# A change to a kernel

A Trainium2 kernel in raw Bass. Each change is traced through the code before it is run; then its result is given, and at the end why.

## The inputs

From the reference program:

~~~python
kernel_name = 'mk_xattn_ffn_d1_seqx_r4_0b0915'
~~~

The reference program's inputs, by name, type and shape:

~~~text
x: float32 [16, 128, 256]
ctx_1024: float32 [16, 128, 256]
L0_xattn_Wq: float32 [256, 256]
L0_xattn_bq: float32 [256]
L0_xattn_Wk: float32 [256, 256]
L0_xattn_bk: float32 [256]
L0_xattn_Wv: float32 [256, 256]
L0_xattn_bv: float32 [256]
L0_xattn_Wp: float32 [256, 256]
L0_xattn_bp: float32 [256]
L0_ffn_w_fc: float32 [1024, 256]
L0_ffn_b_fc: float32 [1024]
L0_ffn_w_proj: float32 [256, 1024]
L0_ffn_b_proj: float32 [256]
~~~

## The kernel

This version passes the check below. Parts that the changes do not touch are left out, as marked.

~~~python
from contextlib import ExitStack
import concourse.bass as bass
from concourse import mybir
B, S, E = 16, 128, 256
NH, HD = 16, 16
HID, BLK, MBITS = 1024, 32, 3
P = 128
RPH = S // NH
NJ = E // HD
NPAIR = B // 2
PT = 2 * S
KC = E // P
EPS = 1e-5
BIG = 1e30
SCALE = HD ** -0.5
TINY = 2.0 ** -126
MAGIC = 1.5 * 2.0 ** (23 - MBITS)
NG, NM = 4, 4
NW = 4
def build_program(nc, x, ctx, Wq, bq, Wk, bk, Wv, bv, Wp, bp, w_fc, b_fc, w_proj, b_proj, out):
    f32, bf16, i32 = mybir.dt.float32, mybir.dt.bfloat16, mybir.dt.int32
    ALU, ACT, AX = mybir.AluOpType, mybir.ActivationFunctionType, mybir.AxisListType
    x_v = x.rearrange("b s e -> s b e")
    ctx_v = ctx.rearrange("b s e -> s b e")
    out_v = out.rearrange("b s e -> s b e")
    es = ExitStack()
    with es:
        def sb(name, shape, dt=f32):
            return es.enter_context(nc.sbuf_tensor(name, shape, dt))
        def sem(name):
            return es.enter_context(nc.semaphore(name))
        ident_f = sb("ident_f", [P, P])
        ident_b = sb("ident_b", [P, P], bf16)
        ones_b = sb("ones_b", [65, P], bf16)
        mask_q = sb("mask_q", [P, 2, P], bf16)
        col_i = sb("col_i", [P, P], i32)
        col_f = sb("col_f", [P, P])
        colt_i = sb("colt_i", [P, P], i32)
        colt_f = sb("colt_f", [P, P])
        row_i = sb("row_i", [P, 1], i32)
        row_lo = sb("row_lo", [P, 1], i32)
        row_hi = sb("row_hi", [P, 1], i32)
        row_f = sb("row_f", [P, 1])
        rlo_f = sb("rlo_f", [P, 1])
        rhi_f = sb("rhi_f", [P, 1])
        rowt_f = sb("rowt_f", [P, 1])
        neg_half = sb("neg_half", [P, 2])
        tick = sb("tick", [P, 1])
        wT = sb("wT", [P, 3, KC, KC, P])
        wpT = sb("wpT", [P, KC, E])
        bias = sb("bias", [P, 3, KC])
        bias_q = sb("bias_q", [P, KC])
        BP, BF, BO, BN = 0, E, E + HID, 2 * E + HID
        b_rows = sb("b_rows", [BN // P, P])
        b_rest = sb("b_rest", [BN // P, P])
        b_part = [sb(f"b_part{n}", [BN // P, P], bf16) for n in range(3)]
        bpart = sb("bpart", [65, BN], bf16)
        fc_rows = sb("fc_rows", [P, HID // P, E])
        pj_rows = sb("pj_rows", [P, KC, HID])
# ... lines 60 to 66 left out
        X = sb("X", [P, B, E])
        XQ = sb("XQ", [P, B, E], bf16)
# ... lines 69 to 77 left out
        QS = [sb(f"QS{n}", [P, NJ // KC * P]) for n in range(2)]
        KS = [sb(f"KS{n}", [P, NJ // KC * P]) for n in range(2)]
        QC = [sb(f"QC{n}", [P, 2 * NM, P]) for n in range(2)]
        VS = [sb(f"VS{n}", [P, NJ // KC * P // 2]) for n in range(2)]
# ... lines 82 to 85 left out
        negm = sb("negm", [P, 4, 2, 2])
        prob = sb("prob", [P, 4, 2, 2, P])
# ... lines 88 to 108 left out
        h_amax = sb("h_amax", [P, HID // BLK])
        h_exp = sb("h_exp", [P, HID // BLK])
        h_mag = [sb(f"h_mag{n}", [P, HID // BLK]) for n in range(2)]
        hqT = [sb(f"hqT{n}", [P, HID // P, P], bf16) for n in range(2)]
        res = [m[:, 0:E] for m in full[0:2]]
        s_banks = es.enter_context(nc.psum_tensor("s_banks", [P, NG, 512], f32))
        bank = [s_banks[:, n, :] for n in range(NG)]
        bank += [es.enter_context(nc.psum_tensor(f"bank{n}", [P, 512], f32)) for n in range(4, 8)]
        t_bank, work0, work1, out_b = bank[4:8]
        down_b, exp_b = bank[6], bank[7]
        names = """x0_in x1_in x_in c0_in c1_in wq_in wk_in wv_in wp_in bias_in brow_in fc_in pj_in
            iota v1_set qs_set warm perm_set row_cast col_cast row_bits wT_in wT_out wp_permuted b_parts b_moved ones_set
            bn1 ag1 eps1 pow1 xn_ready tx_done tx_copied tc_done tc_copied
            proj_done proj_copied q_stacked k_stacked v_stacked q_apart bias_scaled
            s_done max_done exp_done pt_done pt_copied av_done v_done v_copied
            o_copied o_moved lden_done rden_done newton onrm_done y_done y_copied
            bn2 ag2 eps2 pow2 xn2_done amax2 exp2 mag2 round2 xq_done
            w_amax_done w_exp_done w_mag_done w_round fc_ready wtr_done wtr_copied
            tq_done tq_copied f1_done gelu_done h_amax_done h_exp_done h_mag_done h_round hq_done
            th_done th_copied f2_done f2_copied res_done stored0 stored1""".split()
        sm = {n: sem(n) for n in names}
        def quant_exp(eng, dst, src):
            return eng.tensor_scalar(dst.bitcast(i32), src.bitcast(i32), 0x7F800000, None, ALU.bitwise_and)
        def quant_mag(eng, dst, src):
            return eng.tensor_scalar(dst, src, TINY, MAGIC, ALU.max, ALU.mult)
        LAST_OUT = 5
        def hid_b(par):
            return s_banks[:, 2 * par:2 * par + 2, :]
        def apart():
            nc.vector.memset(tick[:, :], 0.0)
        def blocks(ap):
            return ap.rearrange("p (k b) -> p k b", b=BLK)
        def spread(ap, n):
            return ap.unsqueeze(2).to_broadcast([P, n, BLK])
        def v_heads(m):
            return slice(m, m + NM * (P - 1) + 1, NM)
        def y_bank(p):
            return out_b if p == NPAIR - 1 else work1 if p > NPAIR - 4 else work0
        def c_bank(p):
            return out_b if p == 0 else work1
        def x_bank(p):
            return t_bank if p == 0 else work1
        def proj_bank(p, t):
            return work0 if p else (work0, work1, out_b)[t]
        def weight_bank(n):
            return work1 if n == 1 else work0
        def q_bank(t):
            return work0[:, t * P:(t + 1) * P] if t < 2 else t_bank[:, 0:P]
        def pt_bank(k):
            return t_bank
        block = es.enter_context(nc.Block())
        def steps(eng, step):
            for i in range(NPAIR):
                step(i, i % 2, i == 0, i == NPAIR - 1)
        def ahead(i):
            return type(i) is not int or i < NPAIR - 2
        def tiles(eng, tile):
            for t in range(B):
                tile(t, t % 2, t == 0, t == B - 1)
        @block.sync
        def _(sp):
# ... lines 170 to 173 left out
            with nc.allow_non_contiguous_dma(reason="biases, one element per partition"):
                for t, bb in enumerate((bk, bq, bv)):
                    for c in range(KC):
                        sp.dma_start(bias[:, t, c:c + 1],
                                     bb.rearrange("(j c d o) -> c d j o", c=KC, d=HD, o=1)[c]).then_inc(sm["bias_in"], 16)
            sp.dma_start(wp_rows[:, :, :], Wp.rearrange("(a p) e -> p a e", p=P)).then_inc(sm["wp_in"], 16)
            for bb, at, w in ((bp, BP, E), (b_fc, BF, HID), (b_proj, BO, E)):
                sp.dma_start(b_rows[at // P:(at + w) // P, :], bb.rearrange("(r n) -> r n", n=P)).then_inc(sm["brow_in"], 16)
            def stack_rows(p, par, t):
                to, arrived = ((KS, sm["k_stacked"]), (QS, sm["q_stacked"]))[t]
                sp.wait_ge(sm["proj_copied"], 3 * p + t + 1)
                for g in range(NG):
                    if p or t == 0 or g == NG - 1:
                        sp.dma_start(to[par][32 * g:32 * g + HD, :], full[t][:, g * P:(g + 1) * P])\
                          .then_inc(arrived, 16)
            def stack_values(p, par):
                sp.wait_ge(sm["proj_copied"], 3 * p + 3)
                for n in range(2 * NG):
                    sp.dma_start(VS[par][HD * n:HD * n + HD, :], full[2][:, n * 64:(n + 1) * 64])\
                      .then_inc(sm["v_stacked"], 16)
            def load_ctx(p, par):
                sp.wait_ge(sm["tc_done"], p + 1)
                sp.dma_start(cbuf[par][:, :, :], ctx_v[:, bass.ds(2 * p + 4, 2), :]).then_inc(sm[f"c{par}_in"], 16)
            stack_rows(0, 0, 0)
            sp.wait_ge(sm["qs_set"], 2)
            stack_rows(0, 0, 1)
            stack_values(0, 0)
            load_ctx(0, 0)
            load_ctx(1, 1)
            sp.wait_ge(sm["ones_set"], 3)
            sp.wait_ge(sm["b_parts"], 4)
            for n in range(3):
                sp.dma_start(bpart[32 * n:32 * n + 1, :], b_part[n][:, :]).then_inc(sm["b_moved"], 16)
            sp.dma_start(fc_rows[:, :, :], w_fc.rearrange("(a p) e -> p a e", p=P)).then_inc(sm["fc_in"], 16)
            sp.dma_start(pj_rows[:, :, :], w_proj.rearrange("(a p) e -> p a e", p=P)).then_inc(sm["pj_in"], 16)
            def move_out(p):
                sp.wait_ge(sm["o_copied"], 2 * p + 2)
                if p:
                    sp.wait_ge(sm["onrm_done"], p)
                for g in range(NG):
                    for n in range(2):
                        lo = 32 * g + HD * n
                        sp.dma_start(oden[n][:, g, :, :, :].rearrange("p c b x -> p (c b x)"),
                                     oT[lo:lo + HD, :, :, :, :].rearrange("p j b k r -> p (j b k r)"))\
                          .then_inc(sm["o_moved"], 16)
            def step(i, par, first, last):
                if not last:
                    if not first:
                        sp.wait_ge(sm["s_done"], NW * i)
                    stack_rows(i + 1, 1 - par, 0)
                if not first:
                    move_out(i - 1)
                if not last:
                    if not first:
                        sp.wait_ge(sm["q_apart"], i)
                    stack_rows(i + 1, 1 - par, 1)
                    if not first:
                        sp.wait_ge(sm["v_done"], i)
                    stack_values(i + 1, 1 - par)
                if i < NPAIR - 4:
# ... lines 234 to 237 left out
            def tile(t, par, first, last):
                sp.wait_ge(sm["res_done"], t + 1)
                sp.dma_start(out_v[:, bass.ds(t, 1), :], res[par]).then_inc(sm[f"stored{par}"], 16)
            tiles(sp, tile)
            for par in range(2):
                sp.wait_ge(sm[f"stored{par}"], 8 * B)
        @block.scalar
        def _(act):
# ... lines 246 to 248 left out
            act.dma_start(cbuf[1][:, :, :], ctx_v[:, 2:4, :]).then_inc(sm["c1_in"], 16)
            def copy_proj(p, t):
                act.wait_ge(sm["proj_done"], 3 * p + t + 1)
                if type(p) is not int or p:
                    stacked, n_dma = ((sm["k_stacked"], NG), (sm["q_stacked"], NG), (sm["v_stacked"], 2 * NG))[t]
                    act.wait_ge(stacked, 16 * n_dma * p)
                for c in range(KC):
                    src = proj_bank(p, t)[:, c * PT:(c + 1) * PT]
                    if t < 2:
                        ins = nc.scalar.activation(
                            full[t][:, :].rearrange("p (g n c r) -> p c g n r", g=NG, n=2 * NM, c=KC)[:, c],
                            src.rearrange("p (g n r) -> p g n r", g=NG, n=2 * NM), ACT.Identity,
                            bias=(bias_q[:, c:c + 1] if t else bias[:, t, c:c + 1]), scale=(SCALE if t else 1.0))
                    else:
                        for b in range(2):
                            ins = nc.scalar.activation(
                                full[t][:, :].rearrange("p (g b c r m) -> p b c g r m", g=NG, b=2, c=KC,
                                                        r=RPH)[:, b, c],
                                src.rearrange("p (g b m r) -> p b g r m", g=NG, r=RPH, b=2)[:, b],
                                ACT.Identity, bias=bias[:, t, c:c + 1])
                ins.then_inc(sm["proj_copied"], 1)
            def copy_tx(p):
                act.wait_ge(sm["tx_done"], p + 1)
                if p:
                    act.wait_ge(sm["proj_done"], 3 * p - 1)
                nc.scalar.copy(xnT[:, :, :].rearrange("p k t -> p (k t)"), x_bank(p)[:, :]).then_inc(sm["tx_copied"], 1)
            def copy_tc(p):
                act.wait_ge(sm["tc_done"], p + 1)
                if p:
                    act.wait_ge(sm["proj_done"], 3 * p)
                nc.scalar.copy(cT[:, :, :].rearrange("p k t -> p (k t)"), c_bank(p)[:, :]).then_inc(sm["tc_copied"], 1)
            def copy_v(i, par):
                act.wait_ge(sm["v_done"], i + 1)
                if i > 1:
                    act.wait_ge(sm["av_done"], NW * (i - 1))
                nc.scalar.copy(V1[par][:, :, :, :, 0:HD].rearrange("p m g b d -> p (m g b) d"),
                              work1[:, :].rearrange("p (h d) -> p h d", d=HD)).then_inc(sm["v_copied"], 1)
            nc.scalar.preload_act_table_set("natural_log_exp_and_others")
            def copy_wT(n):
                act.wait_ge(sm["wT_in"], n + 1)
                nc.scalar.copy(wT[:, n, :, :, :].rearrange("p k c m -> p (k c m)"), bank[n][:, :])\
                    .then_inc(sm["wT_out"], 1)
# ... lines 291 to 295 left out
            act.wait_ge(sm["bias_in"], 16 * 6)
            copy_proj(0, 0)
            copy_wT(2)
            act.wait_ge(sm["bias_scaled"], 1)
            copy_proj(0, 1)
            act.wait_ge(sm["proj_copied"], 2)
            act.wait_ge(sm["qs_set"], 1)
            for g in range(NG - 1):
                act.dma_start(QS[0][32 * g:32 * g + HD, :], full[1][:, g * P:(g + 1) * P]).then_inc(sm["q_stacked"], 16)
            copy_proj(0, 2)
            copy_tc(1)
            def exps(k):
                act.wait_ge(sm["max_done"], k + 1)
                if k >= 4:
                    act.wait_ge(sm["pt_done"], k - 3)
                for u in range(2):
                    for s in range(2):
                        ins = nc.scalar.activation(prob[:, k % 4, u, s, :],
                                                   s_banks[:, 2 * (k % 2) + u, s * P:(s + 1) * P],
                                                   ACT.Exp, bias=negm[:, k % 4, u, s:s + 1])
                ins.then_inc(sm["exp_done"], 1)
            def invert(p):
                act.wait_ge(sm["o_moved"], 128 * p + 128)
                if p:
                    act.wait_ge(sm["onrm_done"], p)
                nc.scalar.activation(lden[:, :], oden[1][:, :, :, :, :].rearrange("p g c b t -> p (g c b t)"),
                                     ACT.Ln).then_inc(sm["lden_done"], 1)
                act.wait_ge(sm["lden_done"], p + 1)
                nc.scalar.activation(rden[:, :], lden[:, :], ACT.Exp, scale=-1.0).then_inc(sm["rden_done"], 1)
            def copy_tq(t, par):
                act.wait_ge(sm["tq_done"], t + 1)
                if t == 0:
                    act.wait_ge(sm["tq_done"], 2)
                if t >= 2:
                    act.wait_ge(sm["f1_done"], 2 * t - 2)
                nc.scalar.copy(xqT[par][:, :, :].rearrange("p k t -> p (k t)"),
                              q_bank(t).bitcast(bf16)).then_inc(sm["tq_copied"], 1)
            def copy_weights(n):
                act.wait_ge(sm["wtr_done"], n + 1)
                dst = wfcT if n < 2 else wpjT
                d = dst[:, :, :].rearrange("p a e -> p (a e)")[:, (n % 2) * HID:(n % 2 + 1) * HID]
                nc.scalar.copy(d, weight_bank(n)[:, :].bitcast(bf16)).then_inc(sm["wtr_copied"], 1)
            def copy_out(i, b):
                act.wait_ge(sm["av_done"], NW * i + 2 * b + 2)
                if b == 0:
                    act.wait_ge(sm["o_moved"], 128 * i)
                nc.scalar.copy(oT[:, :, b, :, :],
                               out_b[:, :].rearrange("p (k j r) -> p j k r", j=NJ, r=RPH))\
                    .then_inc(sm["o_copied"], 1)
# ... lines 345 to 382 left out
            def gelu(t, par):
                for n in range(2):
                    act.wait_ge(sm["f1_done"], 2 * t + n + 1)
                    nc.scalar.activation(bank[2 * par + n][:, :], bank[2 * par + n][:, :],
                                         ACT.Gelu).then_inc(sm["gelu_done"], 1)
            gelu(0, 0)
            copy_out(NPAIR - 1, 1)
            def copy_th(t, par):
                act.wait_ge(sm["th_done"], t + 1)
                if t >= 2:
                    act.wait_ge(sm["f2_done"], t - 1)
                nc.scalar.copy(hqT[par][:, :, :].rearrange("p a t -> p (a t)"),
                               bank[5][:, :].bitcast(bf16)).then_inc(sm["th_copied"], 1)
            def tile(t, par, first, last):
                if not last:
                    gelu(t + 1, 1 - par)
                if t < B - 2:
                    copy_tq(t + 2, par)
                if t >= 2:
                    copy_rows(t - 2, par)
                if not first:
                    copy_th(t - 1, 1 - par)
            def copy_rows(t, par):
                act.wait_ge(sm["f2_done"], t + 1)
                if t >= 2:
                    act.wait_ge(sm[f"stored{par}"], 8 * (t - par))
                nc.scalar.copy(res[par], down_b[:, 0:E]).then_inc(sm["f2_copied"], 1)
# ... lines 410 to 412 left out
            copy_rows(B - 1, 1)
        @block.gpsimd
        def _(pool):
            nc.gpsimd.iota(col_i[:, :], pattern=[[1, P]], base=0, channel_multiplier=0).then_inc(sm["iota"], 1)
            nc.gpsimd.iota(colt_i[:, :], pattern=[[1, NJ], [NJ, RPH]], base=0, channel_multiplier=0).then_inc(sm["iota"], 1)
            nc.gpsimd.iota(row_i[:, :], pattern=[[0, 1]], base=0, channel_multiplier=1).then_inc(sm["iota"], 1)
            nc.gpsimd.memset(neg_half[:, :], -0.5).then_inc(sm["ones_set"], 1)
            nc.gpsimd.memset(ones_b[:, :], 1.0).then_inc(sm["ones_set"], 1)
            def power1(p):
                pool.wait_ge(sm["eps1"], p + 1)
                nc.gpsimd.tensor_tensor(rs1[:, :], ve1[:, :], neg_half[:, :], ALU.pow).then_inc(sm["pow1"], 1)
            def power2(p):
                pool.wait_ge(sm["eps2"], p + 1)
                nc.gpsimd.tensor_tensor(rs2[:, :], ve2[:, :], neg_half[:, :], ALU.pow).then_inc(sm["pow2"], 1)
            def round_rows(p):
                pool.wait_ge(sm["round2"], p + 1)
                nc.gpsimd.tensor_tensor(XQ[:, bass.ds(2 * p, 2), :].rearrange("p b (k c) -> p (b k) c", c=BLK),
                                        blocks(xr2[:, :, :].rearrange("p b e -> p (b e)")),
                                        spread(x_mag[:, :], 2 * E // BLK), ALU.subtract).then_inc(sm["xq_done"], 1)
            pool.wait_ge(sm["ones_set"], 1)
            power1(0)
            pool.wait_ge(sm["xn_ready"], 2)
            for n in range(2):
                nc.gpsimd.memset(QS[n][:, :], 0.0).then_inc(sm["qs_set"], 1)
            nc.gpsimd.memset(bpart[:, :], 0.0).then_inc(sm["ones_set"], 1)
            for n in range(2):
                nc.gpsimd.memset(V1[n][:, :, :, :, HD:2 * HD], 1.0).then_inc(sm["v1_set"], 1)
            power1(1)
            def queries_apart(p, par):
                pool.wait_ge(sm["q_stacked"], 16 * NG * (p + 1))
                if p > 1:
                    pool.wait_ge(sm["s_done"], NW * (p - 1))
                nc.gpsimd.tensor_copy(QC[par][:, :, :].rearrange("p n (j w) -> p n j w", j=NJ // KC),
                                      QS[par][:, :].rearrange("p (j n w) -> p n j w", j=NJ // KC, n=2 * NM))\
                    .then_inc(sm["q_apart"], 1)
            by_group = [m.rearrange("p (g n t) -> p g n t", g=NG, n=2 * KC)
                        for m in (oden[0][:, :, :, :, :].rearrange("p g c b t -> p (g c b t)"),
                                  oden[1][:, :, :, :, :].rearrange("p g c b t -> p (g c b t)"), rden[:, :])]
            def by_token(ap):
                return ap.rearrange("p (n g t) -> p g n t", g=NG, n=2 * KC)
            def normalise(p):
                pool.wait_ge(sm["rden_done"], p + 1)
                nc.gpsimd.tensor_tensor(by_token(off1[:, :]), by_group[1], by_group[2], ALU.mult)\
                    .then_inc(sm["newton"], 1)
                nc.gpsimd.tensor_tensor(by_token(nout[:, :]), by_group[0], by_group[2], ALU.mult)\
                    .then_inc(sm["newton"], 1)
                pool.wait_ge(sm["newton"], 3 * p + 1)
                nc.gpsimd.tensor_scalar(off2[:, :], off1[:, :], -1.0, 2.0, ALU.mult, ALU.add)\
                    .then_inc(sm["newton"], 1)
                pool.wait_ge(sm["newton"], 3 * p + 3)
                if p:
                    pool.wait_ge(sm["y_done"], p)
                nc.gpsimd.tensor_tensor(onrm[:, :, :, :].rearrange("p c b t -> p (c b t)"), off2[:, :],
                                        nout[:, :], ALU.mult).then_inc(sm["onrm_done"], 1)
            def step(i, par, first, last):
                if i > 1:
# ... lines 469 to 486 left out
            def round_weights(u):
                n, q = divmod(u, 4)
                rows, dst = ((fc_rows, fc_q), (pj_rows, pj_q))[n]
                nb = HID * KC // BLK // 4
                some = slice(q * nb * BLK, (q + 1) * nb * BLK)
                flat = blocks(rows[:, :, :].rearrange("p a e -> p (a e)")[:, some])
                mag = spread(w_mag[n][:, q * nb:(q + 1) * nb], nb)
                pool.wait_ge(sm["w_mag_done"], u + 1)
                nc.gpsimd.tensor_tensor(flat, flat, mag, ALU.add).then_inc(sm["w_round"], 1)
                pool.wait_ge(sm["w_round"], u + 1)
                nc.gpsimd.tensor_tensor(blocks(dst[:, :, :].rearrange("p a e -> p (a e)")[:, some]), flat, mag,
                                        ALU.subtract).then_inc(sm["fc_ready"], 1)
# ... lines 499 to 518 left out
            def add_res(t, par):
                pool.wait_ge(sm["f2_copied"], t + 1)
                nc.gpsimd.tensor_tensor(res[par], res[par], X[:, bass.ds(t, 1), :].rearrange("p o e -> p (o e)"),
                                        ALU.add).then_inc(sm["res_done"], 1)
            tiles(pool, tile)
            add_res(B - 2, 0)
            add_res(B - 1, 1)
        @block.vector
        def _(dve):
            V = nc.vector
            dve.wait_ge(sm["iota"], 3)
            V.tensor_copy(col_f[:, :], col_i[:, :]).then_inc(sm["col_cast"], 1)
            V.tensor_copy(colt_f[:, :], colt_i[:, :]).then_inc(sm["col_cast"], 1)
            V.tensor_copy(row_f[:, :], row_i[:, :]).then_inc(sm["row_cast"], 1)
            V.tensor_scalar(row_lo[:, :], row_i[:, :], RPH - 1, 4, ALU.bitwise_and,
                            ALU.logical_shift_left).then_inc(sm["row_bits"], 1)
            V.tensor_scalar(row_hi[:, :], row_i[:, :], 3, None, ALU.logical_shift_right).then_inc(sm["row_bits"], 1)
            dve.wait_ge(sm["row_bits"], 2)
            V.tensor_copy(rlo_f[:, :], row_lo[:, :]).then_inc(sm["row_cast"], 1)
            V.tensor_copy(rhi_f[:, :], row_hi[:, :]).then_inc(sm["row_cast"], 1)
            dve.wait_ge(sm["row_cast"], 3)
            V.tensor_tensor(rowt_f[:, :], rlo_f[:, :], rhi_f[:, :], ALU.add).then_inc(sm["row_cast"], 1)
            dve.wait_ge(sm["col_cast"], 2)
            V.tensor_scalar(ident_f[:, :], col_f[:, :], row_f[:, :], None, ALU.is_equal).then_inc(sm["perm_set"], 1)
            def stats1(p):
                if type(p) is int and p == 0:
                    dve.wait_ge(sm["x0_in"], 16)
                elif type(p) is int and p == 1:
                    dve.wait_ge(sm["x1_in"], 16)
                else:
                    dve.wait_ge(sm["x_in"], 16)
                for b in range(2):
                    V.bn_stats(st1[:, b, :], X[:, bass.ds(2 * p + b, 1), :].rearrange("p o e -> p (o e)"))\
                        .then_inc(sm["bn1"], 1)
                dve.wait_ge(sm["bn1"], 2 * p + 2)
                apart()
                for b in range(2):
                    V.bn_aggr(mv1[:, b, :], st1[:, b, :]).then_inc(sm["ag1"], 1)
                dve.wait_ge(sm["ag1"], 2 * p + 2)
                V.tensor_scalar(ve1[:, :], mv1[:, :, 1], EPS, None, ALU.add).then_inc(sm["eps1"], 1)
            def norm1(p):
                dve.wait_ge(sm["pow1"], p + 1)
                if type(p) is not int or p:
                    dve.wait_ge(sm["tx_done"], p)
                for b in range(2):
                    V.tensor_scalar(xn[:, b, :], X[:, bass.ds(2 * p + b, 1), :].rearrange("p o e -> p (o e)"),
                                    mv1[:, b, 0:1], rs1[:, b:b + 1], ALU.subtract, ALU.mult)\
                        .then_inc(sm["xn_ready"], 1)
            stats1(0)
            norm1(0)
            V.tensor_scalar(ident_b[:, :], col_f[:, :], row_f[:, :], None, ALU.is_equal).then_inc(sm["ones_set"], 1)
            dve.wait_ge(sm["row_cast"], 4)
            for g in range(2):
                V.tensor_scalar(mask_q[:, g, :], colt_f[:, :], rowt_f[:, :], -BIG, ALU.is_gt, ALU.mult)\
                    .then_inc(sm["ones_set"], 1)
            dve.wait_ge(sm["bias_in"], 16 * 6)
            V.tensor_scalar(bias_q[:, :], bias[:, 1, :], SCALE, None, ALU.mult).then_inc(sm["bias_scaled"], 1)
            stats1(1)
            norm1(1)
            dve.wait_ge(sm["brow_in"], 48)
            V.tensor_copy(b_part[0][:, :], b_rows[:, :]).then_inc(sm["b_parts"], 1)
            dve.wait_ge(sm["b_parts"], 1)
            V.tensor_tensor(b_rest[:, :], b_rows[:, :], b_part[0][:, :], ALU.subtract).then_inc(sm["b_parts"], 1)
            V.tensor_tensor(b_part[1][:, :], b_rows[:, :], b_part[0][:, :], ALU.subtract).then_inc(sm["b_parts"], 1)
            dve.wait_ge(sm["b_parts"], 3)
            V.tensor_tensor(b_part[2][:, :], b_rest[:, :], b_part[1][:, :], ALU.subtract).then_inc(sm["b_parts"], 1)
            dve.wait_ge(sm["wp_in"], 16)
            for a in range(KC):
                V.tensor_copy(wp_perm[:, a, :, :].rearrange("p c (d j) -> p c d j", d=HD),
                              wp_rows[:, a, :].rearrange("p (j c d) -> p c d j", c=KC, d=HD))\
                    .then_inc(sm["wp_permuted"], 1)
            dve.wait_ge(sm["wT_in"], 4)
            V.tensor_copy(wpT[:, :, :].rearrange("p c f -> p (c f)"), bank[3][:, :]).then_inc(sm["wT_out"], 1)
            dve.wait_ge(sm["q_stacked"], 16 * NG)
            V.tensor_copy(QC[0][:, :, :].rearrange("p n (j w) -> p n j w", j=NJ // KC),
                          QS[0][:, :].rearrange("p (j n w) -> p n j w", j=NJ // KC, n=2 * NM)).then_inc(sm["q_apart"], 1)
            def maxes(k):
                dve.wait_ge(sm["s_done"], k // 2 + 1)
                V.tensor_reduce(negm[:, k % 4, :, :],
                                s_banks[:, 2 * (k % 2):2 * (k % 2) + 2, 0:2 * P].rearrange("p u (s t) -> p u s t", s=2),
                                axis=AX.X, op=ALU.max, negate=True).then_inc(sm["max_done"], 1)
            def copy_pt(k):
                dve.wait_ge(sm["pt_done"], k + 1)
                if k >= 4:
                    dve.wait_ge(sm["av_done"], k // 2 - 1)
                V.tensor_copy(probT[:, k % 4, :, :, :].rearrange("p u s t -> p (u s t)"), pt_bank(k)[:, :])\
                    .then_inc(sm["pt_copied"], 1)
            by_group = [m.rearrange("p (g n t) -> p g n t", g=NG, n=2 * KC)
                        for m in (oden[0][:, :, :, :, :].rearrange("p g c b t -> p (g c b t)"),
                                  oden[1][:, :, :, :, :].rearrange("p g c b t -> p (g c b t)"), rden[:, :])]
            def by_token(ap):
                return ap.rearrange("p (n g t) -> p g n t", g=NG, n=2 * KC)
            def normalise_last():
                dve.wait_ge(sm["o_moved"], 128 * NPAIR)
                V.reciprocal(rden[:, :], oden[1][:, :, :, :, :].rearrange("p g c b t -> p (g c b t)"))\
                    .then_inc(sm["newton"], 1)
                dve.wait_ge(sm["newton"], 3 * NPAIR - 2)
                dve.wait_ge(sm["y_done"], NPAIR - 1)
                V.tensor_tensor(by_token(onrm[:, :, :, :].rearrange("p c b t -> p (c b t)")), by_group[0],
                                by_group[2], ALU.mult).then_inc(sm["onrm_done"], 1)
            def residual(p):
                dve.wait_ge(sm["y_done"], p + 1)
                xp = X[:, bass.ds(2 * p, 2), :].rearrange("p b e -> p (b e)")
                V.tensor_tensor(xp, y_bank(p)[:, :], xp, ALU.add).then_inc(sm["y_copied"], 1)
            def stats2(p):
                dve.wait_ge(sm["y_copied"], p + 1)
                apart()
                for b in range(2):
                    V.bn_stats(st2[:, b, :], X[:, bass.ds(2 * p + b, 1), :].rearrange("p o e -> p (o e)"))\
                        .then_inc(sm["bn2"], 1)
                dve.wait_ge(sm["bn2"], 2 * p + 2)
                apart()
                for b in range(2):
                    V.bn_aggr(mv2[:, b, :], st2[:, b, :]).then_inc(sm["ag2"], 1)
                dve.wait_ge(sm["ag2"], 2 * p + 2)
                V.tensor_scalar(ve2[:, :], mv2[:, :, 1], EPS, None, ALU.add).then_inc(sm["eps2"], 1)
            def quantise(p):
                dve.wait_ge(sm["pow2"], p + 1)
                for b in range(2):
                    V.tensor_scalar(xn2[:, b, :], X[:, bass.ds(2 * p + b, 1), :].rearrange("p o e -> p (o e)"),
                                    mv2[:, b, 0:1], rs2[:, b:b + 1], ALU.subtract, ALU.mult)\
                        .then_inc(sm["xn2_done"], 1)
                dve.wait_ge(sm["xn2_done"], 2 * p + 2)
                flat = xn2[:, :, :].rearrange("p b e -> p (b e)")
                V.tensor_reduce(x_amax[:, :], blocks(flat), axis=AX.X, op=ALU.max,
                                apply_absolute_value=True).then_inc(sm["amax2"], 1)
            def quantise_rest(p):
                flat = xn2[:, :, :].rearrange("p b e -> p (b e)")
                dve.wait_ge(sm["amax2"], p + 1)
                quant_exp(V, x_exp[:, :], x_amax[:, :]).then_inc(sm["exp2"], 1)
                dve.wait_ge(sm["exp2"], p + 1)
                if type(p) is not int or p:
                    dve.wait_ge(sm["xq_done"], p)
                quant_mag(V, x_mag[:, :], x_exp[:, :]).then_inc(sm["mag2"], 1)
                dve.wait_ge(sm["mag2"], p + 1)
                V.tensor_tensor(blocks(xr2[:, :, :].rearrange("p b e -> p (b e)")), blocks(flat),
                                spread(x_mag[:, :], 2 * E // BLK), ALU.add).then_inc(sm["round2"], 1)
            def weight_part(u):
                n, q = divmod(u, 4)
                nb = HID * KC // BLK // 4
                rows = (fc_rows, pj_rows)[n][:, :, :].rearrange("p a e -> p (a e)")
                return n, rows[:, q * nb * BLK:(q + 1) * nb * BLK], w_mag[n][:, q * nb:(q + 1) * nb], nb
            def weight_exponents(u):
                n, flat, mag, nb = weight_part(u)
                dve.wait_ge(sm[("fc_in", "pj_in")[n]], 16)
                V.tensor_reduce(w_amax[:, :], blocks(flat), axis=AX.X, op=ALU.max,
                                apply_absolute_value=True).then_inc(sm["w_amax_done"], 1)
                dve.wait_ge(sm["w_amax_done"], u + 1)
                quant_exp(V, w_exp[:, :], w_amax[:, :]).then_inc(sm["w_exp_done"], 1)
                dve.wait_ge(sm["w_exp_done"], u + 1)
                quant_mag(V, mag, w_exp[:, :]).then_inc(sm["w_mag_done"], 1)
            EXPONENTS_AT = {(0, 3): 0, (1, 0): 1, (1, 1): 2, (1, 3): 3, (2, 1): 4, (2, 3): 5, (3, 3): 6, (4, 3): 7}
            def weights_at(i, w):
                if (i, w) in EXPONENTS_AT:
                    weight_exponents(EXPONENTS_AT[i, w])
# ... lines 674 to 717 left out
            def tile(t, par, first, last):
# ... lines 719 to 725 left out
                V.tensor_reduce(h_amax[:, :].rearrange("p (n k) -> p n k", n=2),
                                hid_b(par).rearrange("p n (k b) -> p n k b", b=BLK), axis=AX.X, op=ALU.max,
                                apply_absolute_value=True).then_inc(sm["h_amax_done"], 1)
                dve.wait_ge(sm["h_amax_done"], t + 1)
                exps = h_exp[:, :] if t < 2 or t == LAST_OUT else exp_b[:, 0:HID // BLK]
# ... lines 731 to 749 left out
        def _(pe):
            T = nc.tensor
            def by_rows(to, k, b):
                return to[:, k * PT:(k + 1) * PT].rearrange("p (g b w) -> p g b w", g=NG, b=2)[:, :, b]
            def trans_x(p):
                pe.wait_ge(sm["xn_ready"], 2 * p + 2)
                if p:
                    pe.wait_ge(sm["tc_copied"], p + 1)
                for b in range(2):
                    for k in range(KC):
                        ins = T.transpose(by_rows(x_bank(p), k, b), xn[:, b, P * k:P * k + P], ident_f[:, :])
                ins.then_inc(sm["tx_done"], 1)
            def trans_c(p, par):
                pe.wait_ge(sm[f"c{par}_in"], 8 * (p - par) + 16)
                if p == 1:
                    pe.wait_ge(sm["proj_copied"], 2)
                elif p:
                    pe.wait_ge(sm["v_copied"], p - 1)
                for b in range(2):
                    for k in range(KC):
                        ins = T.transpose(by_rows(c_bank(p), k, b), cbuf[par][:, b, P * k:P * k + P], ident_f[:, :])
                ins.then_inc(sm["tc_done"], 1)
            def project(p, t):
                if t < 2:
                    pe.wait_ge(sm[("tc_copied", "tx_copied")[t]], p + 1)
                if p:
                    pe.wait_ge(sm["proj_copied"], 3 * p + t)
# ... lines 777 to 784 left out
            def trans_w(n):
                pe.wait_ge(sm[("wk_in", "wq_in", "wv_in")[n]], 32)
                for k in range(KC):
                    for c in range(KC):
                        ins = T.transpose(bank[n][:, (KC * k + c) * P:(KC * k + c + 1) * P],
                                          w_rows[:, n, c, P * k:P * k + P], ident_f[:, :])
                ins.then_inc(sm["wT_in"], 1)
            pe.wait_ge(sm["ones_set"], 2)
            for n in range(40):
                ins = T.matmul(bank[3][:, 0:P], ones_b[:, :], ones_b[:, :], start=True, stop=True)
# ... lines 795 to 806 left out
            pe.wait_ge(sm["wp_permuted"], 2)
            for c in range(KC):
                for a in range(KC):
                    ins = T.transpose(bank[3][:, (KC * c + a) * P:(KC * c + a + 1) * P],
                                      wp_perm[:, a, c, :], ident_f[:, :])
            ins.then_inc(sm["wT_in"], 1)
            trans_c(1, 1)
            def scores(i, w, par):
                if w == 0:
                    pe.wait_ge(sm["k_stacked"], 16 * NG * (i + 1))
                    pe.wait_ge(sm["q_apart"], i + 1)
                if w or i:
                    pe.wait_ge(sm["exp_done"], 2 * (NW * i + w))
                for g in range(NG):
                    T.matmul(s_banks[:, g, 0:2 * P], ident_b[:, :], mask_q[:, :, :].rearrange("p s t -> p (s t)"),
                             start=True, stop=False)
                for s in range(2):
                    n = 2 * w + s
                    for g in range(NG):
                        rows = slice(32 * g, 32 * g + HD)
                        ins = T.matmul(s_banks[:, g, s * P:(s + 1) * P], QC[par][rows, n, :],
                                       KS[par][rows, :].rearrange("p (j n w) -> p n j w", j=NJ // KC,
                                                                  n=2 * NM)[:, n],
                                       start=False, stop=(s == 1))
                ins.then_inc(sm["s_done"], 1)
            def transpose_probs(k):
                pe.wait_ge(sm["exp_done"], k + 1)
                if k:
                    pe.wait_ge(sm["pt_copied"], k if pt_bank(k) is t_bank else k - 1)
                for u in range(2):
                    for s in range(2):
                        ins = T.transpose(pt_bank(k)[:, (2 * u + s) * P:(2 * u + s + 1) * P],
                                          prob[:, k % 4, u, s, :], ident_f[:, :])
                ins.then_inc(sm["pt_done"], 1)
            def values(i, par):
                pe.wait_ge(sm["v_stacked"], 16 * 2 * NG * (i + 1))
                if i < NPAIR - 1:
                    pe.wait_ge(sm["tx_copied"], i + 2)
                else:
                    pe.wait_ge(sm["wtr_copied"], 2)
                for m in range(NM):
                    ins = T.transpose(work1[:, m * P:(m + 1) * P], VS[par][:, v_heads(m)], ident_f[:, :])
                ins.then_inc(sm["v_done"], 1)
            def attend(i, w):
                pe.wait_ge(sm["pt_copied"], 2 * (NW * i + w) + 2)
                if w == 0:
                    pe.wait_ge(sm["v_copied"], i + 1)
                if w % 2 == 0 and (w or i):
                    pe.wait_ge(sm["o_copied"], 2 * i + w // 2)
                for s in range(2):
                    b, m = divmod(2 * w + s, NM)
                    for g in range(NG):
                        ins = T.matmul(out_b[32 * g:32 * g + 32, m * P:(m + 1) * P], V1[i % 2][:, m, g, b, :],
                                       probT[:, (2 * w + g // 2) % 4, g % 2, s, :], start=True, stop=True)
                ins.then_inc(sm["av_done"], 1)
            def project_out(p):
# ... lines 863 to 866 left out
                    pe.wait_ge(sm["v_copied"], NPAIR)
                elif p == NPAIR - 2:
                    pe.wait_ge(sm["y_copied"], p)
                else:
                    pe.wait_ge(sm["o_copied"], 2 * NPAIR)
                for b in range(2):
                    o = y_bank(p)[:, b * E:(b + 1) * E]
                    T.matmul(o, ones_b[:, :], bpart[:, BP:BP + E], start=True, stop=False)
                    for c in range(KC):
                        ins = T.matmul(o, onrm[:, c, b, :], wpT[:, c, :], start=False, stop=(c == KC - 1))
                ins.then_inc(sm["y_done"], 1)
            pe.wait_ge(sm["wT_out"], 4)
            pe.wait_ge(sm["ones_set"], 6)
            pe.wait_ge(sm["v1_set"], 2)
            def trans_q(t):
                if t < 2:
                    pe.wait_ge(sm["xq_done"], 1)
                    pe.wait_ge(sm["wtr_copied"], 4)
                elif t == 2:
                    pe.wait_ge(sm["xq_done"], 4)
                    pe.wait_ge(sm["pt_copied"], 2 * NW * NPAIR)
                else:
                    pe.wait_ge(sm["tq_copied"], t)
                    if t == 8:
                        pe.wait_ge(sm["xq_done"], 5)
                    if t >= 10 and t % 2 == 0:
                        pe.wait_ge(sm["xq_done"], t // 2 + 1)
                for k in range(KC):
                    ins = T.transpose(q_bank(t).bitcast(bf16)[:, k * P:(k + 1) * P],
                                      XQ[:, bass.ds(t, 1), P * k:P * k + P].rearrange("p o e -> p (o e)"),
                                      ident_b[:, :])
                ins.then_inc(sm["tq_done"], 1)
            def step(i, par, first, last):
                k = 2 * NW * i
                scores(i, 0, par)
                if not first:
# ... lines 903 to 945 left out
            def trans_weights(n):
# ... lines 947 to 949 left out
                elif n == 1:
                    pe.wait_ge(sm["v_copied"], NPAIR - 1)
                else:
                    pe.wait_ge(sm["wtr_copied"], n - (n == 2))
                dst = weight_bank(n)[:, :].bitcast(bf16).rearrange("p (a m) -> p a m", m=P)
                for a in range(8):
                    if n < 2:
                        src = fc_q[:, a, P * n:P * n + P]
                    else:
                        m, f = divmod(8 * (n - 2) + a, KC)
                        src = pj_q[:, f, P * m:P * m + P]
                    ins = T.transpose(dst[:, a, :], src, ident_b[:, :])
                ins.then_inc(sm["wtr_done"], 1)
            steps(pe, step)
            def ffn_up(t, par):
                pe.wait_ge(sm["tq_copied"], t + 1)
                if t < 2:
                    pe.wait_ge(sm["exp_done"], 2 * NW * NPAIR - 1 + t)
                for n in range(2):
                    if t >= 2:
                        pe.wait_ge(sm["h_round"], 2 * t - 3 + n)
                    o = bank[2 * par + n][:, :]
                    T.matmul(o, ones_b[:, :], bpart[:, BF + 512 * n:BF + 512 * n + 512], start=True, stop=False)
                    for k in range(KC):
                        ins = T.matmul(o, xqT[par][:, k, :], wfcT[:, k, 512 * n:512 * n + 512],
                                       start=False, stop=(k == KC - 1))
                    ins.then_inc(sm["f1_done"], 1)
            transpose_probs(2 * NW * NPAIR - 2)
            ffn_up(0, 0)
            attend(NPAIR - 1, 2)
            transpose_probs(2 * NW * NPAIR - 1)
            ffn_up(1, 1)
            attend(NPAIR - 1, 3)
            def trans_h(t, par):
                pe.wait_ge(sm["hq_done"], t + 1)
                if t == 0:
                    pe.wait_ge(sm["tq_copied"], 2)
                if t >= 1:
                    pe.wait_ge(sm["th_copied"], t)
                dst = bank[5][:, :].bitcast(bf16).rearrange("p (a m) -> p a m", m=P)
                for a in range(HID // P):
                    ins = T.transpose(dst[:, a, :], hq[par][:, a * P:(a + 1) * P], ident_b[:, :])
                ins.then_inc(sm["th_done"], 1)
            def ffn_down(t, par):
                pe.wait_ge(sm["th_copied"], t + 1)
                if t == 0:
                    pe.wait_ge(sm["y_copied"], NPAIR - 1)
                if t >= 1:
                    pe.wait_ge(sm["f2_copied"], t)
                o = down_b[:, 0:E]
                T.matmul(o, ones_b[:, :], bpart[:, BO:BO + E], start=True, stop=False)
                for a in range(HID // P):
                    ins = T.matmul(o, hqT[par][:, a, :], wpjT[:, a, :], start=False, stop=(a == HID // P - 1))
                ins.then_inc(sm["f2_done"], 1)
# ... lines 1004 to 1020 left out
_INS = ['x', 'ctx_1024', 'L0_xattn_Wq', 'L0_xattn_bq', 'L0_xattn_Wk', 'L0_xattn_bk', 'L0_xattn_Wv', 'L0_xattn_bv',
        'L0_xattn_Wp', 'L0_xattn_bp', 'L0_ffn_w_fc', 'L0_ffn_b_fc', 'L0_ffn_w_proj', 'L0_ffn_b_proj']
def kernel(**inputs):
# ... lines 1024 to 1029 left out
    for name in _INS:
        a = np.ascontiguousarray(inputs[name])
        arrays[f"in_{name}"] = a
        args.append(nc.dram_tensor(f"in_{name}", a.shape, mb.dt.from_np(a.dtype), kind="ExternalInput").ap())
    args.append(nc.dram_tensor("out_0", (B, S, E), mb.dt.float32, kind="ExternalOutput").ap())
# ... lines 1035 to 1038 left out
~~~

## The check

Each version is built for the chip and then run in the instruction-level simulator with its race detector on. The run must end, and the outputs must be finite and agree with the reference within bounds. A version can fail by a data race, a semaphore race, a deadlock, NaN or inf, wrong values, a read of memory that it has not written, or a refusal by the build. The simulator fills memory that was never written with NaN and refuses most reads of bytes that still belong to an earlier tile.

## Change 1, to the kernel above

~~~diff
--- before.py
+++ after.py
@@ -12,6 +12,7 @@
 KC = E // P
 EPS = 1e-5
 BIG = 1e30
+LARGEST = 3e38
 SCALE = HD ** -0.5
 TINY = 2.0 ** -126
 MAGIC = 1.5 * 2.0 ** (23 - MBITS)
@@ -32,7 +33,7 @@
         ident_f = sb("ident_f", [P, P])
         ident_b = sb("ident_b", [P, P], bf16)
         ones_b = sb("ones_b", [65, P], bf16)
-        mask_q = sb("mask_q", [P, 2, P], bf16)
+        mask_f = sb("mask_f", [P, P])
         col_i = sb("col_i", [P, P], i32)
         col_f = sb("col_f", [P, P])
         colt_i = sb("colt_i", [P, P], i32)
@@ -258,7 +259,7 @@
                         ins = nc.scalar.activation(
                             full[t][:, :].rearrange("p (g n c r) -> p c g n r", g=NG, n=2 * NM, c=KC)[:, c],
                             src.rearrange("p (g n r) -> p g n r", g=NG, n=2 * NM), ACT.Identity,
-                            bias=(bias_q[:, c:c + 1] if t else bias[:, t, c:c + 1]), scale=(SCALE if t else 1.0))
+                            bias=(bias_q[:, c:c + 1] if t else bias[:, t, c:c + 1]), scale=(-SCALE if t else 1.0))
                     else:
                         for b in range(2):
                             ins = nc.scalar.activation(
@@ -305,14 +306,11 @@
             copy_proj(0, 2)
             copy_tc(1)
             def exps(k):
-                act.wait_ge(sm["max_done"], k + 1)
-                if k >= 4:
-                    act.wait_ge(sm["pt_done"], k - 3)
                 for u in range(2):
                     for s in range(2):
-                        ins = nc.scalar.activation(prob[:, k % 4, u, s, :],
-                                                   s_banks[:, 2 * (k % 2) + u, s * P:(s + 1) * P],
-                                                   ACT.Exp, bias=negm[:, k % 4, u, s:s + 1])
+                        act.wait_ge(sm["max_done"], 4 * k + 2 * u + s + 1)
+                        ins = nc.scalar.activation(prob[:, k % 4, u, s, :], prob[:, k % 4, u, s, :], ACT.Exp,
+                                                   bias=negm[:, k % 4, u, s:s + 1], scale=-1.0)
                 ins.then_inc(sm["exp_done"], 1)
             def invert(p):
                 act.wait_ge(sm["o_moved"], 128 * p + 128)
@@ -568,11 +566,10 @@
             norm1(0)
             V.tensor_scalar(ident_b[:, :], col_f[:, :], row_f[:, :], None, ALU.is_equal).then_inc(sm["ones_set"], 1)
             dve.wait_ge(sm["row_cast"], 4)
-            for g in range(2):
-                V.tensor_scalar(mask_q[:, g, :], colt_f[:, :], rowt_f[:, :], -BIG, ALU.is_gt, ALU.mult)\
-                    .then_inc(sm["ones_set"], 1)
+            V.tensor_scalar(mask_f[:, :], colt_f[:, :], rowt_f[:, :], BIG, ALU.is_gt, ALU.mult)\
+                .then_inc(sm["ones_set"], 1)
             dve.wait_ge(sm["bias_in"], 16 * 6)
-            V.tensor_scalar(bias_q[:, :], bias[:, 1, :], SCALE, None, ALU.mult).then_inc(sm["bias_scaled"], 1)
+            V.tensor_scalar(bias_q[:, :], bias[:, 1, :], -SCALE, None, ALU.mult).then_inc(sm["bias_scaled"], 1)
             stats1(1)
             norm1(1)
             dve.wait_ge(sm["brow_in"], 48)
@@ -594,9 +591,14 @@
                           QS[0][:, :].rearrange("p (j n w) -> p n j w", j=NJ // KC, n=2 * NM)).then_inc(sm["q_apart"], 1)
             def maxes(k):
                 dve.wait_ge(sm["s_done"], k // 2 + 1)
-                V.tensor_reduce(negm[:, k % 4, :, :],
-                                s_banks[:, 2 * (k % 2):2 * (k % 2) + 2, 0:2 * P].rearrange("p u (s t) -> p u s t", s=2),
-                                axis=AX.X, op=ALU.max, negate=True).then_inc(sm["max_done"], 1)
+                if k >= 4:
+                    dve.wait_ge(sm["pt_done"], k - 3)
+                for u in range(2):
+                    for s in range(2):
+                        V.tensor_tensor_reduce(prob[:, k % 4, u, s, :],
+                                               s_banks[:, 2 * (k % 2) + u, s * P:(s + 1) * P], mask_f[:, :],
+                                               1.0, LARGEST, ALU.add, ALU.min, negm[:, k % 4, u, s:s + 1])\
+                            .then_inc(sm["max_done"], 1)
             def copy_pt(k):
                 dve.wait_ge(sm["pt_done"], k + 1)
                 if k >= 4:
@@ -816,10 +818,7 @@
                     pe.wait_ge(sm["k_stacked"], 16 * NG * (i + 1))
                     pe.wait_ge(sm["q_apart"], i + 1)
                 if w or i:
-                    pe.wait_ge(sm["exp_done"], 2 * (NW * i + w))
-                for g in range(NG):
-                    T.matmul(s_banks[:, g, 0:2 * P], ident_b[:, :], mask_q[:, :, :].rearrange("p s t -> p (s t)"),
-                             start=True, stop=False)
+                    pe.wait_ge(sm["max_done"], 8 * (NW * i + w))
                 for s in range(2):
                     n = 2 * w + s
                     for g in range(NG):
@@ -827,7 +826,7 @@
                         ins = T.matmul(s_banks[:, g, s * P:(s + 1) * P], QC[par][rows, n, :],
                                        KS[par][rows, :].rearrange("p (j n w) -> p n j w", j=NJ // KC,
                                                                   n=2 * NM)[:, n],
-                                       start=False, stop=(s == 1))
+                                       start=True, stop=True)
                 ins.then_inc(sm["s_done"], 1)
             def transpose_probs(k):
                 pe.wait_ge(sm["exp_done"], k + 1)
@@ -964,7 +963,7 @@
             def ffn_up(t, par):
                 pe.wait_ge(sm["tq_copied"], t + 1)
                 if t < 2:
-                    pe.wait_ge(sm["exp_done"], 2 * NW * NPAIR - 1 + t)
+                    pe.wait_ge(sm["max_done"], 4 * (2 * NW * NPAIR - 1 + t))
                 for n in range(2):
                     if t >= 2:
                         pe.wait_ge(sm["h_round"], 2 * t - 3 + n)
~~~

### Trace

1. The hunks, in order.
 - A constant `LARGEST = 3e38` is added.
 - `mask_q` (bf16 [P, 2, P]) is replaced by `mask_f` (f32 [P, P]).
 - `copy_proj` for t = 1 takes scale `-SCALE`, touching `full[1]`.
 - `exps(k)` waits on `max_done` per (u, s), drops its `pt_done` wait, and works in place on `prob` with scale -1.
 - The DVE mask set-up goes from two instructions on `ones_set` to one. `bias_q` takes `-SCALE`.
 - `maxes(k)` becomes four `tensor_tensor_reduce` instructions. They read `s_banks` and `mask_f`, write `prob` and `negm`, and add 4 to `max_done`. A `pt_done` wait is added.
 - `scores` waits on `max_done` in place of `exp_done`, loses its four mask matmuls, and uses `start=True, stop=True`.
 - `ffn_up` for t < 2 waits on `max_done`.

2. Mask storage and value. The old buffer took 2·128·2 = 512 bytes per partition and the new one takes 128·4 = 512, so space is unchanged. `mask_f` is BIG where `colt_f > rowt_f` and 0 elsewhere. 1e30 is finite in f32 and below 3e38. The printed uses of `mask_q` are all replaced.

3. Sign of the scores. Q is `-SCALE`·projection + `bias_q`, and `bias_q` is now `-SCALE`·bias, so both terms flip together. S' = -S. The DVE forms S' + mask, and its minimum is -(max of unmasked S), which is what `negm` held before. The activation gives exp(-(S' + mask) + negm) = exp(S - max), with masked places near exp(-1e30) = 0. The column layout of each s half is the same P columns that the two copies of `mask_q` covered. The arithmetic closes.

4. Is `bias_q` ready before use? `copy_proj(0, 1)` follows `act.wait_ge(sm["bias_scaled"], 1)`, and that increment stays. It closes.

5. Counting `max_done`. Each k adds 4. `exps(0)` waits for 1, 2, 3, 4. `exps(5)` waits for 21 to 24, and `exps(63)` for 253 to 256. The increments sit on one FIFO engine, each on its own instruction, so value 4k+2u+s+1 means that exact write of `prob` and `negm` is complete.

6. Is `prob` slot k % 4 free when the DVE writes it? For k = 4, `dve.wait_ge(sm["pt_done"], k - 3)` waits for 1, so `transpose_probs(0)` has finished. That transpose waited for `exp_done` 1, so ScalarE has also finished with `negm` slot 0. For k = 63 the wait is for 60, which covers k = 59. The wait removed from `exps` is thus carried by the DVE wait through `max_done`. It closes for both buffers.

7. Are the score banks free? `scores(i, w)` waits for 8·(NW·i + w). For (0, 1) that is 8, meaning k = 0 and 1 are both consumed, which covers all four banks. For (3, 2) it is 112 = 4·28, meaning k up to 27, and unit 14 starts at k = 28. For (7, 3) it is 248, meaning k up to 61. ScalarE no longer reads these banks in `exps`, so the DVE count suffices. For `ffn_up`, t = 0 waits for 4·63 = 252 (k = 62, banks 0 and 1), and t = 1 waits for 256 (k = 63, banks 2 and 3). These are right.

8. Does `start=True` on the s = 1 matmul damage the s = 0 half in the same bank? The Trainium skill's page on PSUM says the first-matmul flag clears only the written bits of the bank and leaves data. Each half is one complete matmul in disjoint columns, with nothing accumulated later. The loop puts different g values in different banks, so different row tiles do not share one at once. It closes.

9. Operands of the new DVE instruction. It has one PSUM input (`s_banks`) and one SBUF input (`mask_f`), which respects the limit of one PSUM tensor input. The outputs are f32 in SBUF. In-place ACTIVATE on identical f32 patterns is ordinary elementwise work. The Trainium skill does not describe the positional arguments of `tensor_tensor_reduce`; scale 1.0, start 3e38, add, min and an accumulator operand read consistently.

10. Is `mask_f` complete before the first `maxes(0)` on the same engine? The skill's VectorE page warns that program order does not protect a read after a write. The DVE waits on `s_done` 1, and PE reaches `scores` only after `pe.wait_ge(sm["ones_set"], 6)`. That puts the weight on the count of `ones_set`, taken next.

11. Increments of `ones_set` before the change:
 - Pool `neg_half` 1
 - Pool `ones_b` 1
 - Pool `bpart` 1
 - DVE `ident_b` 1
 - DVE `mask_q` loop, `for g in range(2)`, 2

 The total is 6, exactly the constant of the PE wait. After the change the loop is gone and one `mask_f` instruction gives 1, so the total is 3 + 1 + 1 = 5.

12. Is the PE wait lowered too? The diff's PE hunks touch `scores` and `ffn_up` only. `pe.wait_ge(sm["ones_set"], 6)` stands between `project_out` and `trans_q`, at the top level of the tensor block and before `steps(pe, step)`. It runs unconditionally, once. The other waits on this semaphore are Pool for 1, PE for 2 and SP for 3, and all are reachable with 5.

13. Could an omitted line supply the sixth? The printed increments summed to exactly 6 before, the threshold that waits for every set-up item. Some set-up regions are not printed, so the question stays open only to that extent; no printed line adds another.

14. Consequence. PE stops at value 5 before its first `scores(0, 0, 0)`, so `s_done` never reaches 1. The DVE stops in `maxes(0)` at `s_done` >= 1. ScalarE stops in `exps(0)` at `max_done` >= 1. SP and Pool wait on later counts, and the output stores are never issued. Nothing that is waiting can raise `ones_set`, because both producing streams have already passed all their increments. This is the same on every schedule.

15. Weighing. The score path itself, with its in-place `prob`, the `negm` slots and the new bank release counts, is consistent, and would not be reached. A refusal of the new instruction by the build is a small possibility. The certain fault is a semaphore total of 5 against a wait for 6, so the forecast is a hang at the PE wait before the main loop.

Verdict before the run: it deadlocks (chance of passing: 3 in 100).

### Result

The version deadlocked.

~~~text
DeadlockException: Deadlock detected!
simulate(): machine quiescent with 32 timeline(s) still parked — deadlock:
  core 0 I-1383: parked on SemWait { wait: SyncWait { sync_type: semaphore, id: 129, ant_name: Some("eps1"), wait_mode: sem_ge_imm, wait_value: Some(3), wait_reg: None }, receive_overhead_ns: 35 }
  core 0 I-1671: parked on SemWait { wait: SyncWait { sync_type: semaphore, id: 143, ant_name: Some("s_done"), wait_mode: sem_ge_imm, wait_value: Some(1), wait_reg: None }, receive_overhead_ns: 7 }
[cut]
~~~

## Trying a fix

Steps 11 to 14 found it. The message's `s_done` wait for 1 is the DVE's in `maxes(0)`, behind PE at `ones_set` 6 of 5; `eps1` 3 is Pool's `power1(2)`, further downstream. The repair must match PE's threshold to the single `mask_f` increment.

~~~diff
--- before.py
+++ after.py
@@ -876,5 +876,5 @@
                 ins.then_inc(sm["y_done"], 1)
             pe.wait_ge(sm["wT_out"], 4)
-            pe.wait_ge(sm["ones_set"], 6)
+            pe.wait_ge(sm["ones_set"], 5)
             pe.wait_ge(sm["v1_set"], 2)
             def trans_q(t):
~~~

Five is the whole total, so the PE still waits for `ident_b`, `bpart` and `mask_f`, and `scores` can start. The waits for 1, 2 and 3 keep their meaning. The risk is what the hang hid: the argument meaning of `tensor_tensor_reduce`, and the new `pt_done` wait in `maxes` against a DVE order that is not printed. The printed counts of `max_done` close, so passing is likely. Chance of passing: 80 in 100.

The patched version passed the check.

The patched version passed, so the total of `ones_set` is at least 5. The accumulating instruction and the DVE order held too. It was not run on a chip. The patch cures the fault and gives up nothing. That `eps1` 3 lies "further downstream" is likely, since the DVE's main-loop order is not printed. SP's wait for 3 does not by itself name the `bpart` memset; `pow1` and then `b_parts` 4 order it.

## Why change 1 failed

The rule, from the code, is that a `wait_ge` above the total of all increments is never met. Before the change, the two increments of the `for g in range(2)` mask loop brought the total up to PE's 6. A chip would hang as well (not run). The skill's hang page lists an unsatisfiable set of semaphore waits among the usual causes.

The trace in hindsight. The forecast was right; steps 11 and 12 decided it. The bank-release numbers in step 7 recount: 8, 112 = 4·28, 248 = 4·62, 252 and 256. Step 13 rested partly on left-out lines: the two runs differ only in PE's threshold, so five increments come and no sixth does. Step 15's doubt about the build is settled as well: the patched version keeps `tensor_tensor_reduce` with those arguments and was built and simulated.

To carry over. When a change merges or removes instructions that carry `then_inc` on a semaphore, sum all its increments again and compare the total with every wait on it, including waits in code that the diff leaves alone.
